# A change to a kernel

A Trainium2 kernel in Tile. Each change is traced through the code before it is run; then its result is given, and at the end why.

## The inputs

From the reference program:

~~~python
kernel_name = 'mk_cond_seq_d1_seqx_r2_4bd396'
~~~

The reference program's inputs, by name, type and shape:

~~~text
x: float32 [8, 1024, 512]
cond_1024: float32 [8, 512]
L0_cond_Wqkv: float32 [512, 1536]
L0_cond_Wproj: float32 [512, 512]
L0_cond_bproj: float32 [512]
L0_cond_W1: float32 [512, 2048]
L0_cond_b1: float32 [2048]
L0_cond_W2: float32 [2048, 512]
L0_cond_b2: float32 [512]
L0_cond_g1: float32 [512]
L0_cond_be1: float32 [512]
L0_cond_g2: float32 [512]
L0_cond_be2: float32 [512]
L0_cond_Wada: float32 [512, 3072]
L0_cond_bada: float32 [3072]
~~~

## The kernel

This version passes the check below. Parts that the changes do not touch are left out, as marked.

~~~python
from contextlib import ExitStack
import concourse.bass as bass
import concourse.tile as tile
from concourse import mybir
from concourse.bass import ts
from concourse.masks import make_causal_mask, make_identity
from concourse._compat import with_exitstack
F32 = mybir.dt.float32
BF16 = mybir.dt.bfloat16
AF = mybir.ActivationFunctionType
ALU = mybir.AluOpType
AX = mybir.AxisListType
PSUM = bass.MemoryType.PSUM
H = 16
EPS = 1e-5
MASKED = -1e30
# ... lines 17 to 36 left out
):
    nc = tc.nc
    B, T, D = x.shape
    HD = W1.shape[1]
    P = 128
    hd = D // H
    scale = float(hd) ** -0.5
    TB = 512
    NTT = TB // P
    NHALF = T // TB
    NC = D // P
    NF = HD // P
    HPG = P // hd
    NMOD = 6 * NC
    NQ = HD // D
    HB = D // 2
    RING = 9
    const = ctx.enter_context(tc.tile_pool(name="const", bufs=1))
    wp = ctx.enter_context(tc.tile_pool(name="wp", bufs=RING))
    kvp = ctx.enter_context(tc.tile_pool(name="kvp", bufs=3))
    act = ctx.enter_context(tc.tile_pool(name="act", bufs=2))
    xrp = ctx.enter_context(tc.tile_pool(name="xrp", bufs=1))
    pp = ctx.enter_context(tc.tile_pool(name="pp", bufs=1))
    rowp = ctx.enter_context(tc.tile_pool(name="rowp", bufs=1))
    tmp = ctx.enter_context(tc.tile_pool(name="tmp", bufs=2))
    small = ctx.enter_context(tc.tile_pool(name="small", bufs=2))
    kept = ctx.enter_context(tc.tile_pool(name="kept", bufs=1, space=bass.MemoryType.DRAM))
    ps_st = ctx.enter_context(tc.tile_pool(name="ps_st", bufs=1, space=PSUM))
    ps_po = ctx.enter_context(tc.tile_pool(name="ps_po", bufs=1, space=PSUM))
    ps_l = ctx.enter_context(tc.tile_pool(name="ps_l", bufs=1, space=PSUM))
    ctx.enter_context(tc.manual_schedule())
    blocks = [(b, h) for b in range(B) for h in range(NHALF)]
    NB = len(blocks)
    now = {"PE": 0.0, "DVE": 0.0, "ACT": 0.0, "POOL": 0.0}
    written, left = {}, {}
    shape = [None]
# ... lines 73 to 76 left out
    table = [None]
    spent = [0.0]
    def due(reads=(), writes=()):
        t = 0.0
        for k in reads:
            t = max(t, written.get(k, 0.0))
# ... lines 83 to 85 left out
    def note(engine, ns, reads=(), writes=(), port=False):
        start = max(now[engine], due(reads, writes))
        if port:
            start = max([start] + [b for a, b in pool_spans if a <= start < b])
        end = start + ns
        now[engine] = end
        if engine == "POOL":
            pool_spans.append((start, end))
            del pool_spans[:-16]
        for k in reads:
            left[k] = max(left.get(k, 0.0), end + SYNC)
        for k in writes:
            written[k] = end + SYNC
        return end
    def note_pe(ns, form, reads=(), writes=()):
        now["PE"] = max(now["PE"], due(reads, writes))
        if shape[0] != form:
            shape[0] = form
            now["PE"] += SWITCH
        note("PE", ns, reads)
        spent[0] += ns
        for k in writes:
            written[k] = now["PE"] + PIPE
    def note_act(ns, func, reads=(), writes=()):
        if func is not None and table[0] != func:
# ... lines 111 to 116 stand in the diff
    margin = [1500]
    def either(out, a, b, op, reads, writes):
        n = 1
        for d in out.shape[1:]:
            n *= d
        on_dve, on_pool = 60 + 1.24 * n, 120 + 2.28 * n
        t = due(reads, writes)
        if max(now["DVE"], t) + on_dve + margin[0] < max(now["POOL"], t) + on_pool:
            nc.vector.tensor_tensor(out, a, b, op)
            note("DVE", on_dve, reads, writes, port=True)
        else:
            nc.gpsimd.tensor_tensor(out, a, b, op)
            note("POOL", on_pool, reads, writes)
    banks = [ps_l.tile([P, TB], F32, tag=f"l{i}", name=f"bank_{i}") for i in range(3)]
    live = [False] * len(banks)
# ... lines 132 to 142 left out
    def copy_out(dst, bank, src, writes=(), last=True):
        key = ("l", bank)
        if sooner([key], writes, 690, 585) == "DVE":
            nc.vector.tensor_copy(dst, src)
            note("DVE", 690, [key], writes)
        else:
            nc.scalar.copy(dst, src)
            note_act(585, None, [key], writes)
        live[bank] = not last
    def combine_out(out, bank, src, other, reads=(), writes=(), op=ALU.add, last=True):
        nc.vector.tensor_tensor(out, src, other, op)
        note("DVE", 690, [("l", bank), *reads], writes)
        live[bank] = not last
    def matmul(ps, lhsT, rhs, start, stop, reads=(), bank=None):
        for j in range(HPG):
            r = slice(j * hd, (j + 1) * hd)
            nc.tensor.matmul(
                ps[r, :], lhsT[:, r], rhs, start=start, stop=stop, skip_group_check=True
            )
        n = 1
        for d in rhs.shape[1:]:
            n *= d
        note_pe(2 * COLUMN * n, "columns", reads, [] if bank is None else [("l", bank)])
# ... lines 166 to 185 left out
    for w in range(1, NB):
        n = w - 1
        m = mlp_steps(n)
        even = blocks[n][1] == 0
        rows_a = [("rows", blocks[n][0], "a")] if even else []
        rows_m = [("rows", blocks[n][0], "m")] if even else []
        own = m[:1] + ([("load_xa", w + 2)] if w + 2 < NB else []) + m[1:3]
        own += [("norm_a", w + 2)] if w + 2 < NB else []
        if w == NB - 1:
# ... lines 195 to 197 left out
        else:
# ... lines 199 to 202 left out
            at = [("at", w + 2)] if w + 2 < NB else []
            if blocks[w][1] == 0:
# ... lines 205 to 210 left out
    n = NB - 1
    plan[NB] = [("load_xr", n), late[0], ("beside", late[1]), ("proj", n), ("mt", n)] + mlp_steps(n)
    kept_sums = {}
    column_source = {"k": (Wqkv, 1), "q": (Wqkv, 0), "v": (Wqkv, 2)}
    def source_of(step):
        kind = step[0]
        if kind == "u":
            return W1, step[-1]
        return column_source[kind]
    ORDER = ("A11", "A12", "S2", "S1", "S3", "S4", "A22")
    DOWN_ORDER = (("A11", "S1"), ("S4", "A12"), ("S2",), ("S3", "A22"))
# ... lines 222 to 228 stand in the diff
        kind = step[0]
        if kind == "mod":
            return [(Wada, step[1], kh, fh) for kh, fh in RAW]
        if kind == "gates":
            return [(Wada, GATES[step[1]][0], kh, fh) for kh, fh in RAW]
        if kind == "beside":
            return pieces_of(step[1])
# ... lines 236 to 243 left out
        if kind == "sums":
            return [(*source_of(step[1:]), kh, fh) for kh, fh in RAW]
        if raw_step(step):
            return []
        if kind in ("k", "q", "v", "u"):
# ... lines 249 to 251 left out
    order = [at for w in range(-1, NB + 1) for step in plan[w] for at in pieces_of(step)]
# ... lines 253 to 256 left out
        parts = sum(8 * MM * len(DOWN_ORDER[step[2]]) for step in plan[w] if step[0] == "d")
        return parts + sum(costs.get(step[0], 0) for step in plan[w])
    ring, used, taken = [], set(), [0]
    def fetch():
        while len(ring) < len(order) and (len(ring) < RING or len(ring) - RING in used):
# ... lines 262 to 266 left out
            w = wp.tile([P, D], F32, tag="w", name=f"w_{i}")
            if len(at) == 4:
                nc.sync.dma_start(w.rearrange("p (k n) -> p k n", n=HB), quarter(*at))
# ... lines 270 to 273 left out
            ring.append(w)
# ... lines 275 to 279 left out
        fetch()
        assert len(ring) > i
        return ring[i]
    def release(*indices):
        used.update(indices)
        fetch()
    def halves(i):
# ... lines 287 to 293 stand in the diff
    for v, n in vecs:
# ... lines 295 to 301 stand in the diff
        for t in range(NTT):
            xt = pool.tile([P, D], F32, tag=tag, name=f"{tag}_{n}_{t}", bufs=NTT)
            nc.sync.dma_start(xt, x[b, h * TB + t * P : h * TB + (t + 1) * P, :])
            tiles.append(xt)
        return tiles
    x_pre = {0: load_x(0, tmp, "hat")}
# ... lines 308 to 331 stand in the diff
    condT = const.tile([P, NC, B], F32, tag="condT", name="condT")
    nc.vector.tensor_copy(condT, pc)
    pcols = banks[1][:, :n_rows]
    nc.tensor.transpose(pcols, rows, ident[:n_rows, :n_rows])
    cols = const.tile([P, n_rows], F32, tag="cols", name="cols")
    nc.vector.tensor_copy(cols, pcols)
    modT = const.tile([P, NMOD, B], F32, tag="modT", name="modT")
    def modulation(i):
        at = take(4)
        part = {kf: halves(j) for kf, j in zip(RAW, at)}
        yield [], [BANK]
        bank = lin_bank()
        pm = banks[bank][:, : NC * B].rearrange("p (c b) -> p c b", b=B)
        for c in range(NC):
            for k in range(NC):
                w = part[k // 2, c // 2][:, k % 2, ts(c % 2, P)]
                matmul(pm[:, c, :], w, condT[:, k, :], k == 0, k == NC - 1, bank=bank)
                note("PE", 90)
                yield [], []
        release(*at)
        combine_out(
            modT[:, ts(i, NC), :],
            bank,
            pm,
            cols[:, O_BADA + i * NC : O_BADA + (i + 1) * NC].unsqueeze(2).to_broadcast([P, NC, B]),
        )
    def half(i, size):
        return slice(i * size, (i + 1) * size)
    def spread(o):
        return cols[:, o : o + NC].unsqueeze(2).to_broadcast([P, NC, B])
    def norm_columns(name, shift_at, gain_at, o_g, o_b):
        gain = const.tile([P, NC, B], F32, tag=f"gain{name}", name=f"gain{name}")
        shift = const.tile([P, NC, B], F32, tag=f"shift{name}", name=f"shift{name}")
        one_plus = small.tile([P, NC, B], F32, tag="onep", name=f"onep{name}")
        nc.vector.tensor_scalar(one_plus, modT[:, ts(gain_at, NC), :], 1.0, None, ALU.add)
        nc.vector.tensor_tensor(gain, one_plus, spread(o_g), ALU.mult)
        nc.vector.tensor_tensor(shift, one_plus, spread(o_b), ALU.mult)
        nc.vector.tensor_tensor(shift, shift, modT[:, ts(shift_at, NC), :], ALU.add)
        return gain, shift
    columns_of = {}
    gate_rows = {}
    kept_rows = {}
    def gates(kind):
        i, bias = GATES[kind]
# ... lines 376 to 384 stand in the diff
        for fh in range(2):
            for k in range(NC):
                if fh + k:
                    yield [], []
                nc.tensor.matmul(
                    ps[:, half(fh, HB)], condT[:, k, :], part[k // 2, fh][:, k % 2, :],
                    start=fh + k == 0, stop=k == NC - 1, skip_group_check=True,
                )
# ... lines 393 to 405 stand in the diff
    jobs = []
    def add_job(job, reads, first=False):
        at = sum(1 for other in jobs if other[2]) if first else len(jobs)
        jobs.insert(at, (job, reads, first))
    def run_jobs(everything=False):
        while jobs and (
            everything or (now["DVE"] <= now["PE"] and due(jobs[0][1]) <= now["PE"])
# ... lines 413 to 415 left out
    def run_pool_jobs(everything=False):
        while pool_jobs and (
            everything or (now["POOL"] <= now["PE"] and due(pool_jobs[0][1]) <= now["PE"])
# ... lines 419 to 422 left out
    def excursion(job, reads, first=False):
        if alone[0]:
            job()
        else:
            excursions.insert(0 if first else len(excursions), (job, reads))
    def run_excursions(limit=None):
        n = len(excursions) if limit is None else min(limit, len(excursions))
# ... lines 430 to 437 left out
    def normalize(tiles, key, sources):
        for t in range(NTT):
            written["hat", key, t] = NEVER
        mv = small.tile([P, NTT, 2], F32, tag="mv", name=f"mv_{key}")
        rstd = small.tile([P, NTT], F32, tag="rstd", name=f"rstd_{key}")
        offset = small.tile([P, NTT], F32, tag="offset", name=f"offset_{key}")
        got = []
        def statistics(t):
            st = small.tile([P, nc.vector.BN_STATS_DIM], F32, tag="st", name=f"st_{key}_{t}")
            nc.vector.bn_stats(st, tiles[t])
            nc.vector.bn_aggr(mv[:, t, :], st)
            note("DVE", 850, [sources[t]], [("mv", key)])
            if t == NTT - 1:
# ... lines 451 to 459 stand in the diff
            for t, xt in enumerate(tiles):
                xh = xt
                if key[0] == "m":
                    xh = tmp.tile([P, D], F32, tag="hat", name=f"xh_{key}_{t}", bufs=NTT)
                if key == "a0" and t % 2:
                    nc.vector.tensor_scalar(
                        xh, xt, rstd[:, t : t + 1], offset[:, t : t + 1], ALU.mult, ALU.add
                    )
                    note("DVE", 700, [("rstd", key)], [("hat", key, t)])
                else:
                    nc.scalar.activation(
                        xh, xt, AF.Identity, bias=offset[:, t : t + 1], scale=rstd[:, t : t + 1]
                    )
                    note_act(800, None, [("rstd", key)], [("hat", key, t)])
                got.append(xh)
            hats[key] = got
        for t in range(NTT):
            add_job(lambda t=t: statistics(t), [sources[t]], key[0] == "m")
    def normalize_tile(xt, key, t, source):
        mv = small.tile([P, 2], F32, tag="mv1", name=f"mv_{key}_{t}")
        rstd = small.tile([P, 1], F32, tag="rstd1", name=f"rstd_{key}_{t}")
        offset = small.tile([P, 1], F32, tag="offset1", name=f"offset_{key}_{t}")
        st = small.tile([P, nc.vector.BN_STATS_DIM], F32, tag="st", name=f"st_{key}_{t}")
# ... lines 483 to 493 stand in the diff
            nc.scalar.activation(xh, xt, AF.Identity, bias=offset, scale=rstd)
            note_act(800, None, [("rstd", key, t)], [("hat", key, t)])
            hats.setdefault(key, []).append(xh)
        return apply
    def modulated(key, gain, shift, b, guards):
        for t in ("B11", "B21", "B22", "T1", "T2", "T3", "T4"):
            written[key, t] = NEVER
        yield [("hat", key, 0), *guards], [BANK]
        got = hats.pop(key)
        xm = act.tile([P, NC, TB], F32, tag="xm", name=f"xm_{key}")
        sums = act.tile([P, 3, 2, HB], F32, tag="t", name=f"t_{key}")
        one, two = slice(0, 2), slice(2, 4)
        left_half, right_half = slice(0, HB), slice(HB, TB)
        part = {
# ... lines 508 to 515 left out
        xm_of[key] = part
        at = {t: (key, t) for t in part}
        for c in range(NC):
# ... lines 519 to 521 left out
            for t in range(NTT):
                if t:
                    yield [("hat", key, t)], []
                nc.tensor.transpose(banks[bank][:, ts(t, P)], got[t][:, ts(c, P)], ident)
                note_pe(TR, "whole", [("hat", key, t)], [("l", bank)])
            writes = [at["B11"], at["T1"]] if c < 2 else [at["B21"], at["B22"]]
            if sooner([("l", bank)], writes, 770, 780) == "DVE":
                nc.vector.tensor_scalar(
                    xm[:, c, :], banks[bank], gain[:, c, b : b + 1], shift[:, c, b : b + 1],
                    ALU.mult, ALU.add,
                )
                note("DVE", 770, [("l", bank)], writes)
            else:
                nc.scalar.activation(
                    xm[:, c, :], banks[bank], AF.Identity,
                    bias=shift[:, c, b : b + 1], scale=gain[:, c, b : b + 1],
# ... lines 538 to 549 left out
        bank = lin_bank()
# ... lines 551 to 555 left out
    qTs, kTs, vs = {}, {}, {}
# ... lines 557 to 562 left out
        at = kept.tile([P, D], F32, tag=f"kept_{LABEL[id(w)]}_{i}_{a}", name=f"kept_{LABEL[id(w)]}_{i}_{a}")
        kept_sums[id(w), i, a] = at
        nc.sync.dma_start(at, piece)
    def weight_sums(step, part):
        w, i = source_of(step)
        stage = act.tile([P, NC, TB], F32, tag="hT", name=f"sums_{step[0]}_{i}", bufs=NQ)
        got = {"A11": part[0, 0], "A12": part[1, 0], "A21": part[0, 1], "A22": part[1, 1]}
        for j, (out, a, b, op) in enumerate(SUMS):
            got[out] = stage[:, j, :].rearrange("p (k n) -> p k n", n=HB)
            nc.gpsimd.tensor_tensor(got[out], got[a], got[b], op)
            keys = [("sums", *step, x) for x in (a, b)]
# ... lines 574 to 578 left out
    def preparation():
        todo = [(w, i) for w in (W1, W2) for i in range(NQ)]
        loaded = []
        def load(w, i):
            stage = act.tile([P, NC, TB], F32, tag="hT", name=f"prep_{LABEL[id(w)]}_{i}", bufs=NQ)
            got = {}
# ... lines 585 to 590 left out
        while loaded:
            if todo:
                load(*todo.pop(0))
            w, i, got, ready = loaded.pop(0)
            if (w is W2, i) == (True, 0):
                written["prepared up"] = 0.0
            for out, a, b, op, name in IN_PLACE:
                yield ready
                keys = [("prep", w is W2, i, a), ("prep", w is W2, i, b)]
# ... lines 600 to 614 left out
    def sum_weights(step):
        at = take(4)
        part = {kf: halves(j) for kf, j in zip(RAW, at)}
# ... lines 618 to 621 left out
    def strassen(step, x, dest, target, row, done):
# ... lines 623 to 631 left out
        def product(a, t, bank=None):
            start = bank is None
            reads = [(x, t)] + ([("sums", *step, a)] if raw and a[0] == "S" else [])
            for i in range(2):
                for k in range(2):
# ... lines 637 to 645 left out
                    first, second = w[a][:, k, :], xm_of[x][t][:, k, :]
# ... lines 647 to 656 left out
        def partial(kind):
            return tmp.tile([P, 2, HB], F32, tag=kind, name=f"{kind}_{name}", bufs=1)
# ... lines 659 to 661 left out
        copy_out(p1, a, blocks_of(a), [k1], last=False)
        before = tail_key[0]
# ... lines 664 to 670 left out
        u2 = partial("u2")
# ... lines 672 to 677 left out
        combine_out(u4, c, blocks_of(c), u2, [k2], [k4], last=False)
        d = yield from product("S3", "T3")
        combine_out(dest(1, 1), d, blocks_of(d), u4, [k4], [target], last=False)
        key = ("tail", *step)
# ... lines 682 to 690 left out
        written[key] = NEVER
# ... lines 692 to 721 left out
    residual, stored = {}, {}
    y_count, y_keys = [0], {}
    def y_key(kind, new=False):
        if kind not in y_keys or new:
# ... lines 726 to 729 left out
    def add_to(xt, other, reads, writes, op=ALU.add):
        either(xt, xt, other, op, [*reads, *writes], writes)
    def project_out(n):
        at = take(NC)
# ... lines 734 to 767 left out
                following = normalize_tile(xt, f"m{n}", t, ("xr", n, t))
# ... lines 769 to 778 left out
            normalize(tiles, f"m{n}", [("xr", n, t) for t in range(NTT)])
# ... lines 780 to 807 left out
    def settle(n, f, t, y, ky):
        c = half(f, HB)
        gate = gate_rows["gm"][:, c].unsqueeze(1).to_broadcast([P, 2, HB])
        keys = [("xr", n, 2 * t), ("xr", n, 2 * t + 1)]
# ... lines 812 to 819 left out
    def down(n, part):
        left_half, right_half = slice(0, HB), slice(HB, TB)
        at = iter(take(NQ * len(DOWN_ORDER[part])))
# ... lines 823 to 834 left out
        def product(operand):
            kh, tokens = places[operand]
            reads = [(n, operand), ("g", n, 2 * kh), ("g", n, 2 * kh + 1)]
            bank = None
            for i in range(NQ):
                p = next(at)
                for k in range(2):
                    c = 2 * i + k
                    hT = hTs[n, 2 * kh + c // NC][:, c % NC, tokens]
                    for m in range(2):
# ... lines 845 to 849 left out
                        matmul(
                            banks[bank][:, ts(m, HB)], hT[:, ts(m, P)], halves(p)[:, k, :],
# ... lines 852 to 854 left out
            return bank, banks[bank].rearrange("p (i n) -> p i n", n=HB)
        def last_product(u3, next_pieces):
            kh, tokens = places["B21"]
            c = half(1, HB)
            gate = gate_rows["gm"][:, c]
            xr = residual[n]
            b, h = blocks[n]
            for m in range(2):
                nc.vector.tensor_tensor(u3[:, m, :], u3[:, m, :], gate, ALU.mult)
                nc.vector.tensor_tensor(xr[:, m, c], xr[:, m, c], u3[:, m, :], ALU.add)
                note("DVE", 800, [key("u3")], [("xr", n, m)])
            for m in range(2):
                yield [(n, "B21")], [BANK]
                bank = lin_bank()
                for i in range(NQ):
                    for k in range(2):
# ... lines 871 to 873 left out
                        hT = hTs[n, 2 * kh + at_q // NC][:, at_q % NC, tokens]
                        matmul(
                            banks[bank][:, :HB], hT[:, ts(m, P)], halves(next_pieces[i])[:, k, :],
                            at_q == 0, at_q == 2 * NQ - 1, [(n, "B21")], bank,
                        )
                y = tmp.tile([P, HB], F32, tag="y", name=f"y_last_{m}")
                nc.vector.tensor_tensor(y, banks[bank][:, :HB], gate, ALU.mult)
                nc.vector.tensor_tensor(xr[:, m, c], xr[:, m, c], y, ALU.add)
                note("DVE", 800, [("l", bank)], [("xr", n, m)])
                live[bank] = False
                r0 = h * TB + m * P
                nc.sync.dma_start(out[b, r0 : r0 + P, :], xr[:, m, :])
            release(*next_pieces)
        def stage(kind, tag, bufs=1):
            return tmp.tile([P, 2, HB], F32, tag=tag, name=f"{kind}_d_{n}", bufs=bufs)
        def key(kind):
            return {"u1": "p1", "u3": "p1", "u5": "u4", "u2": "u2"}.get(kind) or y_key(kind)
# ... lines 891 to 902 stand in the diff
        elif part == 1:
            bank, ps = yield from product("B22")
            got["v3"] = stage("v3", "y", 2)
            y_key("v3", True)
            combine_out(got["v3"], bank, ps, got["u5"], [key("u5")], [key("v3")])
            combine(nc.vector, "B22", "B22", "B12")
            combine(nc.gpsimd, "B11", "B22", "B11")
            bank, ps = yield from product("B21")
            y = stage("y11", "y", 2)
            y_key("y11", True)
            combine_out(y, bank, ps, got["u1"], [key("u1")], [key("y11")])
            combine(nc.gpsimd, "B21", "B21", "B22")
            settle(n, 0, 0, y, key("y11"))
        elif part == 2:
            bank, ps = yield from product("B22")
            u2 = got["u2"] = stage("u2", "u2")
            combine_out(u2, bank, ps, got["u1"], [key("u1")], [key("u2")])
# ... lines 920 to 925 stand in the diff
            u3 = stage("u3", "p1")
            combine_out(u3, bank, ps, u2, [key("u2")], [key("u3")])
            add_to(u5, u3, [key("u3")], [key("u5")])
            settle(n, 1, 1, u5, key("u5"))
            store(n, 1)
            if n == NB - 1:
                yield from last_product(u3, next_pieces=[next(at) for _ in range(NQ)])
                return
            bank, ps = yield from product("B21")
            y = stage("y21", "y", 2)
            y_key("y21", True)
            combine_out(y, bank, ps, u3, [key("u3")], [key("y21")])
# ... lines 938 to 941 left out
    def perform(step):
        kind = step[0]
        if kind == "mod":
            yield from modulation(step[1])
        elif kind == "norm_columns_a":
            columns_of["a"] = norm_columns("a", 0, 1, O_G1, O_BE1)
        elif kind == "gates":
            yield from gates(step[1])
        elif kind == "columns_m":
            columns_of["m"] = norm_columns("m", 3, 4, O_G2, O_BE2)
        elif kind == "load_xa":
            x_pre[step[1]] = load_x(step[1], tmp, "hat")
            written["x", f"a{step[1]}"] = now["PE"] + 6000
        elif kind == "load_xr":
            n = step[1]
            b, h = blocks[n]
            if n == NB - 2:
                xr = kvp.tile([P, NTT, D], F32, tag="kT", name=f"xr_{n}")
            else:
                xr = xrp.tile([P, NTT, D], F32, tag="xr", name=f"xr_{n}")
            residual[n] = xr
            for t in range(NTT):
# ... lines 964 to 1034 left out
        before = spent[0]
        advance(min(threads(), key=lambda thread: wait_of(thread[1])))
# ... lines 1037 to 1069 left out
    groups = [(n, g) for n in range(NB) for g in range(NC)]
    def score_units(n, g):
        h = blocks[n][1]
        whole = [[(qt, kh, 0, TB, g)] for kh in range(h) for qt in range(NTT)]
        for tri in TRIANGLE:
            parts, at = [], 0
            for i in tri:
                w = TB - i * P
                parts.append((NTT - 1 - i, h, at, w, g))
                at += w
            if tri == [2]:
                if g % 2:
                    continue
                parts.append((*parts[0][:2], at, w, g + 1))
            whole.append(parts)
        return [(n, g, parts) for parts in whole]
    def weight_units(n, g):
        h = blocks[n][1]
        whole = [[(k, 0, TB, g)] for k in range(h * NTT)]
        for tri in TRIANGLE:
            parts, at = [], 0
            for i in tri:
                parts.append((h * NTT + i, at, TB - i * P, g))
                at += TB - i * P
            if tri == [2]:
                if g % 2:
                    continue
                parts.append((parts[0][0], at, TB - 2 * P, g + 1))
            whole.append(parts)
        return whole
    units = [u for ng in groups for u in score_units(*ng)]
    first_unit, at_unit = {}, 0
    for ng in groups:
        first_unit[ng] = at_unit
        at_unit += len(score_units(*ng))
    unit_at = [0]
    maxima = {}
    rows_due = []
# ... lines 1108 to 1118 stand in the diff
            if (n, gg) not in maxima:
                maxima[n, gg] = small.tile([P, 2, NTT, HPG], F32, tag="mx", name=f"mx_{n}_{gg}")
        reads = [("qT", n), ("kT", n - h + parts[0][1])]
        if (
            linear_wait() > 3000
            and not any(live)
            and wait_of((reads, ["st"])) > wait_of((reads, [BANK])) + 1000
# ... lines 1126 to 1131 left out
    def scores_by_heads(n, g, parts, reads):
        h = blocks[n][1]
        for some in (range(HPG - 1), range(HPG - 1, HPG)):
            step_aside(reads, [BANK])
            of = {j: lin_bank() for j in some}
            for qt, kh, c0, w, gg in parts:
                for j, bank in of.items():
                    r = slice(j * hd, (j + 1) * hd)
                    nc.tensor.matmul(
                        banks[bank][:, c0 : c0 + w],
                        qTs[n][r, gg, ts(qt, P)],
                        keys_of(n, kh)[r, gg, :w],
                        start=True,
                        stop=True,
                        skip_group_check=True,
# ... lines 1147 to 1166 stand in the diff
        sc = ps_st.tile([P, HPG, TB], F32, tag="st", name=f"sc_{n}_{g}_{parts[0][0]}_{parts[0][1]}")
        for qt, kh, c0, w, gg in parts:
            for j in range(HPG):
                r = slice(j * hd, (j + 1) * hd)
                nc.tensor.matmul(
                    sc[:, j, c0 : c0 + w],
                    qTs[n][r, gg, ts(qt, P)],
                    keys_of(n, kh)[r, gg, :w],
                    start=True,
                    stop=True,
# ... lines 1177 to 1203 stand in the diff
        engine.tensor_copy(high, m)
        engine.tensor_tensor(rest, m, high, ALU.subtract)
        engine.tensor_copy(middle, rest)
        engine.tensor_tensor(low, rest, middle, ALU.subtract)
        for _ in range(4):
            if on_pool:
                note("POOL", 250, [("mx", n, g)], [("rows", n, g)])
            else:
                note("DVE", 180, [("mx", n, g)], [("rows", n, g)], port=True)
        rows_due.append((n, g))
    def maxima_rows():
        while rows_due:
# ... lines 1216 to 1218 left out
            for qt in range(NTT):
                for j in range(HPG):
                    r = slice(j * hd, (j + 1) * hd)
                    nc.tensor.matmul(
                        banks[bank][r, ts(qt, P)], mcols[:, qt, r], ident_b,
                        start=True, stop=True, skip_group_check=True,
                    )
            note_pe(TB * COLUMN / 2, "columns", [("rows", n, g)], [("l", bank)])
            row = tmp.tile([P, TB], BF16, tag="mrow", name=f"mrow_{n}_{g}")
            nc.scalar.copy(row, banks[bank])
            note_act(585, None, [("l", bank)], [("mrow", n, g)])
            live[bank] = False
            m_rows[n, g] = row
    free_p = list(range(3))
    first_end, unadded = (0, NC - 1), []
    outs, totals = {}, {}
    def weights_T(n, g, parts):
        h = blocks[n][1]
        qT = qTs[n]
        reads = [("qT", n), ("kT", n)] + [("mrow", n, gg) for gg in {part[3] for part in parts}]
# ... lines 1239 to 1244 stand in the diff
                nc.tensor.matmul(
# ... lines 1246 to 1263 stand in the diff
                )
            note_pe(2.5 * COLUMN * w, "rows", reads, ["st"])
# ... lines 1266 to 1271 stand in the diff
            for _, c0, _, _ in parts:
                diagonal = pT[:, :, c0 : c0 + P]
                nc.gpsimd.affine_select(
                    diagonal,
                    diagonal,
                    pattern=[[0, HPG], [1, P]],
                    compare_op=ALU.is_ge,
# ... lines 1279 to 1282 left out
                note("POOL", 700, [("p", slot)], [("p", slot)])
        return pT, slot
    def weigh(n, g, parts, pT, slot, last):
        h = blocks[n][1]
        reads = [("p", slot), ("v", n - h + parts[-1][0] // NTT)]
# ... lines 1288 to 1291 left out
        for k, c0, w, _ in parts:
            v = vs[n - h + k // NTT]
            for j in range(HPG):
                r = slice(j * hd, (j + 1) * hd)
                nc.tensor.matmul(
                    po[r, TB - w :],
                    v[:, k % NTT, g * P + j * hd : g * P + (j + 1) * hd],
                    pT[:, j, c0 : c0 + w],
                    start=(k == 0),
                    stop=last,
                    skip_group_check=True,
                )
            note_pe(2 * COLUMN * w, "columns", reads, ["po"])
    def finish(n, g):
# ... lines 1306 to 1309 left out
        bank = lin_bank()
        terms = [(0, TB, acc, slot)] + [(c0, w, pT, slot) for parts, pT, slot in more for _, c0, w, _ in parts]
        for i, (c0, w, term, held) in enumerate(terms):
            for j in range(HPG):
                r = slice(j * hd, (j + 1) * hd)
                nc.tensor.matmul(
                    banks[bank][r, TB - w :], ones[:, :hd], term[:, j, c0 : c0 + w],
                    start=i == 0, stop=i == len(terms) - 1, skip_group_check=True,
                )
            note_pe(2 * COLUMN * w, "columns", [("acc", n, g), ("p", held)], [("l", bank)])
        free_p.extend([slot, *(held for *_, held in more)])
# ... lines 1321 to 1363 stand in the diff
            unadded.append((parts, pT, slot))
            return
        acc, first = totals[n, g]
        for _, c0, w, _ in parts:
            for j in range(HPG):
                into = acc[:, j, TB - w :]
                keys = [("p", slot)], [("acc", n, g), ("p", first)]
                if j % 2 and (n, g) == groups[-1]:
                    nc.vector.tensor_tensor(into, into, pT[:, j, c0 : c0 + w], ALU.add)
                    note("DVE", 150 + 2 * w, *keys, port=True)
                else:
                    nc.gpsimd.tensor_tensor(into, into, pT[:, j, c0 : c0 + w], ALU.add)
                    note("POOL", 230 + 2.07 * w, *keys)
    def attend():
        previous = None
        for n in range(NB):
            h = blocks[n][1]
            slots = []
            mine = sum(exp_need(parts) for g in range(NC) for parts in weight_units(n, g))
            for g in range(NC):
# ... lines 1384 to 1386 left out
                for k in range(n_slots):
                    upto = len(units)
                    if nxt < len(groups):
                        lo, m = first_unit[groups[nxt]], len(score_units(*groups[nxt]))
                        upto = lo + min(m, -(-(k + 2) * m // over))
                        if (n, g) == (0, NC - 1) and k < n_slots - 1:
                            upto = lo + k
                        if k == n_slots - 1 and nxt + 1 < len(groups):
                            upto += max(1, len(score_units(*groups[nxt + 1])) // n_slots)
                    slots.append((g, k, n_slots, upto))
            mine += sum(score_need(*unit) for unit in units[unit_at[0] : slots[-1][3]])
            stream["rate"] = planned_time(n) / mine * (0.7 if n == 0 else 1.0)
            written["free for k", n + 2 if n % 2 else n + 1] = 0.0
            written["free for k", n + 1] = 0.0
            for g, k, n_slots, upto in slots:
# ... lines 1402 to 1419 left out
                while unit_at[0] < upto:
                    ns = score_need(*units[unit_at[0]])
# ... lines 1422 to 1424 left out
                    pace(ns)
                if previous is None:
                    maxima_rows()
        return previous
    def close(n, g, parts, pT, slot, last):
        until(lambda: n - blocks[n][1] + parts[-1][0] // NTT in valued)
        own, other = [[part for part in parts if (part[3] == g) == of] for of in (True, False)]
# ... lines 1432 to 1434 left out
        elif parts[0][0] > 0 and (n, g) != first_end:
            free_p.append(slot)
        if parts[0][0] == 0:
            totals[n, g] = (pT, slot)
            if (n, g) in shared:
# ... lines 1440 to 1442 left out
                if (n, g) != first_end:
                    free_p.append(slot)
# ... lines 1445 to 1448 left out
        scores(*units[unit_at[0]])
        unit_at[0] += 1
    def pace(ns):
        stream["due"] += ns * stream["rate"]
    def exp_need(parts):
        used = parts[-1][1] + parts[-1][2]
# ... lines 1455 to 1461 stand in the diff
        written["attended", n] = NEVER
        written["v done", n] = NEVER
        written["m used", n] = NEVER
        if n > 1:
            written["free for v", n] = NEVER
        if n > 2:
            written["free for k", n] = NEVER
    for t in range(NTT):
        written["att", NB - 1, t] = NEVER
    normalize(x_pre.pop(0), "a0", [("x", "a0")] * NTT)
# ... lines 1472 to 1478 left out
    until(lambda: main[0] is None)
    alone[0] = False
    open_main(range(NB + 1), 1.0)
# ... lines 1482 to 1486 left out
    written["attended", NB - 1] = 0.0
# ... lines 1488 to 1507 left out
_OUTS = [((8, 1024, 512), "float32")]
def kernel(**inputs):
# ... lines 1510 to 1516 left out
    for name in _INS:
        a = _np.ascontiguousarray(inputs[name])
        arrays[f"in_{name}_dram"] = a
        args.append(
            nc.dram_tensor(
# ... lines 1522 to 1524 left out
    for i, (shape, dtype) in enumerate(_OUTS):
        dt = _mybir.dt.from_np(_np.dtype(dtype))
        args.append(nc.dram_tensor(f"out_{i}_dram", shape, dt, kind="ExternalOutput").ap())
# ... lines 1528 to 1530 left out
    got = tuple(r.results[0][f"out_{i}_dram"] for i in range(len(_OUTS)))
    return got[0]
~~~

## The check

Each version is built for the chip and then run in the instruction-level simulator with its race detector on. The run must end, and the outputs must be finite and agree with the reference within bounds. A version can fail by a data race, a semaphore race, a deadlock, NaN or inf, wrong values, a read of memory that it has not written, or a refusal by the build. The simulator fills memory that was never written with NaN and refuses most reads of bytes that still belong to an earlier tile. Tile gives a tile its slot at its first write; tiles of one tag take their slots in the order in which the code first writes them, while other ready work may be reordered; a deadlock over slots is found when the kernel is built. The race detector takes semaphore waits and drains, with what follows from them, as order. Queue order serves between TensorE's matmuls and transposes, except in the row-tile case below; on another engine it does not order a compute instruction's write after an earlier compute instruction's read, whatever the distance. It also counts as data races, when nothing orders them, two engines on one PSUM bank and 32-partition quadrant, reads included; two matmuls from different row tiles of one tiling mode into one bank and quadrant; and two Pool instructions in which different Q7 cores both read or both write the same 16 partitions, the cores being counted from each operand's start partition. A wait on an engine's compute instruction covers its earlier compute instructions. Most reads of SBUF or PSUM bytes last written under another tensor's name are refused, padding included.

## Change 1, to the kernel above

~~~diff
--- before.py
+++ after.py
@@ -111,6 +111,9 @@
             table[0] = func
             ns += TABLE
         note("ACT", ns, reads, writes)
+    def exp_table():
+        if table[0] != "exp":
+            nc.scalar.preload_act_table_set("natural_log_exp_and_others")
     def sooner(reads, writes, dve, act):
         t = due(reads, writes)
         return "DVE" if max(now["DVE"], t) + dve <= max(now["ACT"], t) + act else "ACT"
@@ -222,7 +225,7 @@
     AT = {"A11": (0, 0), "A12": (1, 0), "A22": (1, 1)}
     FULL = {"A11": (0, 0), "A12": (1, 0), "A21": (0, 1), "A22": (1, 1)}
     RAW = ((0, 0), (1, 0), (0, 1), (1, 1))
-    GATES = {"a": (2, bproj), "m": (5, b2)}
+    GATES = {"a": (2, bproj), "m": (5, None)}
     def raw_step(step):
         return step[0] in ("k", "q", "v") and step[1] == 0
     def pieces_of(step):
@@ -287,7 +290,7 @@
         return piece(i).rearrange("p (k n) -> p k n", n=HB)
     cond_sb = tmp.tile([P, TB], F32, tag="y", name="cond_sb")[:B, :]
     nc.sync.dma_start(cond_sb, cond)
-    vecs = [(g1, NC), (be1, NC), (g2, NC), (be2, NC), (bproj, NC), (b2, NC), (b1, NF), (bada, NMOD)]
+    vecs = [(g1, NC), (be1, NC), (g2, NC), (be2, NC), (bproj, NC), (b1, NF), (bada, NMOD)]
     n_rows = sum(n for _, n in vecs)
     rows = tmp.tile([P, TB], F32, tag="y", name="rows")[:n_rows, :P]
     at, r0 = [], 0
@@ -295,7 +298,7 @@
         nc.scalar.dma_start(rows[r0 : r0 + n, :], v.rearrange("(c p) -> c p", p=P))
         at.append(r0)
         r0 += n
-    O_G1, O_BE1, O_G2, O_BE2, O_BPROJ, O_B2, O_B1, O_BADA = at
+    O_G1, O_BE1, O_G2, O_BE2, O_BPROJ, O_B1, O_BADA = at
     def load_x(n, pool, tag):
         b, h = blocks[n]
         tiles = []
@@ -308,24 +311,26 @@
     fetch()
     ident = const.tile([P, P], F32, tag="ident", name="ident")
     make_identity(nc, ident)
-    mask = const.tile([P, 2 * P], F32, tag="mask", name="mask")
-    for i in range(2):
-        make_causal_mask(nc, mask[:, ts(i, P)], MASKED)
+    mask = const.tile([P, TB], F32, tag="mask", name="mask")
+    nc.gpsimd.memset(mask, 0.0)
+    make_causal_mask(nc, mask[:, TB - P :], MASKED)
     eps = const.tile([P, 1], F32, tag="eps", name="eps")
     nc.gpsimd.memset(eps, EPS)
     ones = const.tile([P, P], F32, tag="ones", name="ones")
     nc.gpsimd.memset(ones, 1.0)
     minus_ones = const.tile([P, P], BF16, tag="minus_ones", name="minus_ones")
     nc.gpsimd.memset(minus_ones, -1.0)
+    b2_rows = const.tile([P, 2, HB], F32, tag="b2_rows", name="b2_rows")
+    nc.scalar.dma_start(b2_rows.rearrange("p a n -> p (a n)"), b2.unsqueeze(0).to_broadcast([P, D]))
+    nc.gpsimd.tensor_tensor(b2_rows[:, 1, :], b2_rows[:, 1, :], b2_rows[:, 0, :], ALU.subtract)
     mcols = const.tile([P, NTT, P], BF16, tag="mcols", name="mcols")
     nc.gpsimd.memset(mcols, 0.0)
     ident_b = const.tile([P, P], BF16, tag="ident_b", name="ident_b")
     nc.vector.tensor_copy(ident_b, ident)
     cond_act = tmp.tile([P, TB], F32, tag="top", name="cond_act", bufs=1)[:B, :]
     nc.scalar.activation(cond_act, cond_sb, AF.Silu)
-    warm = const.tile([P, 1], F32, tag="warm", name="warm")
-    nc.scalar.activation(warm, eps, AF.Sqrt)
-    table[0] = "sqrt"
+    exp_table()
+    table[0] = "exp"
     pc = banks[0][:, : NC * B].rearrange("p (c b) -> p c b", b=B)
     for c in range(NC):
         nc.tensor.transpose(pc[:, c, :], cond_act[:, ts(c, P)], ident[:B, :B])
@@ -376,9 +381,10 @@
         at = take(4)
         part = {kf: halves(j) for kf, j in zip(RAW, at)}
         b_gate = tmp.tile([P, D], F32, tag="y", name=f"b_gate_{kind}")[:B, :]
-        b_out = tmp.tile([P, D], F32, tag="y", name=f"b_out_{kind}")[:B, :]
         nc.sync.dma_start(b_gate, bada[i * D : (i + 1) * D].unsqueeze(0).to_broadcast([B, D]))
-        nc.sync.dma_start(b_out, bias.unsqueeze(0).to_broadcast([B, D]))
+        if bias is not None:
+            b_out = tmp.tile([P, D], F32, tag="y", name=f"b_out_{kind}")[:B, :]
+            nc.sync.dma_start(b_out, bias.unsqueeze(0).to_broadcast([B, D]))
         yield [], [BANK]
         bank = lin_bank()
         ps = banks[bank][:B, :]
@@ -393,13 +399,16 @@
                 note_pe(2 * COLUMN * HB, "columns", [], [("l", bank)])
         release(*at)
         combine_out(b_gate, bank, ps, b_gate)
-        nc.vector.tensor_tensor(b_out, b_out, b_gate, ALU.mult)
-        note("DVE", 700, port=True)
-        for name, row in ((f"g{kind}", b_gate), (f"gb{kind}", b_out)):
+        made = [(f"g{kind}", b_gate)]
+        if bias is not None:
+            nc.vector.tensor_tensor(b_out, b_out, b_gate, ALU.mult)
+            note("DVE", 700, port=True)
+            made.append((f"gb{kind}", b_out))
+        for name, row in made:
             kept_rows[name] = kept.tile([B, D], F32, tag=f"kept_{name}", name=f"kept_{name}")
             nc.sync.dma_start(kept_rows[name], row)
     def gate_broadcasts(b, kind):
-        for name in (f"g{kind}", f"gb{kind}"):
+        for name in [name for name in (f"g{kind}", f"gb{kind}") if name in kept_rows]:
             row = rowp.tile([P, D], F32, tag=f"row{name}", name=f"row_{name}_{b}")
             nc.sync.dma_start(row, kept_rows[name][b : b + 1, :].to_broadcast([P, D]))
             gate_rows[name] = row
@@ -451,9 +460,10 @@
                 excursion(root, [("mv", key)])
                 excursion(apply, [("rstd", key)])
         def root():
-            nc.scalar.activation(rstd, mv[:, :, 1], AF.Sqrt, bias=eps)
-            note_act(300, "sqrt", [("mv", key)], [("rstd", key)])
-            nc.vector.reciprocal(rstd, rstd)
+            exp_table()
+            nc.scalar.activation(rstd, mv[:, :, 1], AF.Ln, bias=eps)
+            nc.scalar.activation(rstd, rstd, AF.Exp, scale=-0.5)
+            note_act(500, "exp", [("mv", key)], [("rstd", key)])
             nc.vector.scalar_tensor_tensor(offset, mv[:, :, 0], -1.0, rstd, ALU.mult, ALU.mult)
             note("DVE", 360, [("rstd", key)], [("rstd", key)], port=True)
         def apply():
@@ -483,11 +493,12 @@
         nc.vector.bn_stats(st, xt)
         nc.vector.bn_aggr(mv, st)
         note("DVE", 850, [source], [("mv", key, t)])
-        nc.scalar.activation(rstd, mv[:, 1:2], AF.Sqrt, bias=eps)
-        note_act(300, "sqrt", [("mv", key, t)], [("rstd", key, t)])
+        exp_table()
+        nc.scalar.activation(rstd, mv[:, 1:2], AF.Ln, bias=eps)
+        nc.scalar.activation(rstd, rstd, AF.Exp, scale=-0.5)
+        note_act(500, "exp", [("mv", key, t)], [("rstd", key, t)])
         written["hat", key, t] = NEVER
         def apply():
-            nc.vector.reciprocal(rstd, rstd)
             nc.vector.scalar_tensor_tensor(offset, mv[:, 0:1], -1.0, rstd, ALU.mult, ALU.mult)
             note("DVE", 360, [("rstd", key, t)], [("rstd", key, t)], port=True)
             xh = tmp.tile([P, D], F32, tag="hat", name=f"xh_{key}_{t}", bufs=NTT)
@@ -891,12 +902,11 @@
         got = partials
         if part == 0:
             yield [("g", n, 0), ("g", n, 1), "prepared"], []
-            for i in range(NTT):
-                add_to(residual[n][:, i, :], gate_rows["gbm"], [("row", "gbm")], [("xr", n, i)])
             combine(nc.vector, "B12", "B12", "B11")
             bank, ps = yield from product("B11")
             got["u1"] = stage("p1", "p1")
-            copy_out(got["u1"], bank, ps, [key("u1")])
+            b2_low = b2_rows[:, :1, :].to_broadcast([P, 2, HB])
+            combine_out(got["u1"], bank, ps, b2_low, [], [key("u1")])
             bank, ps = yield from product("B12")
             got["u5"] = stage("p5", "u4")
             copy_out(got["u5"], bank, ps, [key("u5")])
@@ -920,6 +930,7 @@
             v3 = got["v3"]
             add_to(v3, u2, [key("u2")], [key("v3")])
             settle(n, 0, 1, v3, key("v3"))
+            add_to(u2, b2_rows[:, 1:, :].to_broadcast([P, 2, HB]), [], [key("u2")])
         else:
             u2, u5 = got["u2"], got["u5"]
             bank, ps = yield from product("B11")
@@ -1108,11 +1119,6 @@
     m_rows = {}
     def keys_of(n, kh):
         return kTs[n - blocks[n][1] + kh]
-    def diagonals(parts, sc):
-        if parts[-1][4] == parts[0][4]:
-            first, span = parts[0][3] - P, len(parts) * P
-            return span, sc[:, :, first : first + span]
-        return 2 * P, sc.rearrange("p j (a c) -> p j a c", c=2 * P)[:, :, :, P:]
     def scores(n, g, parts):
         h = blocks[n][1]
         for gg in {part[4]: None for part in parts}:
@@ -1147,20 +1153,27 @@
                     )
                 note_pe(2 * COLUMN * w, "rows", reads, [("l", bank) for bank in of.values()])
             for j, bank in of.items():
-                if parts[0][1] == h:
-                    span, place = diagonals(parts, banks[bank].unsqueeze(1))
-                    place = place[:, 0]
-                    shape_of = mask[:, :span]
-                    if len(place.shape) == 3:
-                        shape_of = shape_of.rearrange("p (a c) -> p a c", c=P)
-                    nc.vector.tensor_tensor(place, place, shape_of, ALU.add)
-                    note("DVE", 120 + 1.04 * span, [("l", bank)])
-                for qt, kh, c0, w, gg in parts:
-                    nc.vector.tensor_reduce(
-                        maxima[n, gg][:, kh, qt, j : j + 1], banks[bank][:, c0 : c0 + w], axis=AX.X, op=ALU.max
-                    )
-                    note("DVE", 170 + w, [("l", bank)], [("mx", n, gg)])
+                row_maxima(n, parts, (j, j + 1), banks[bank].unsqueeze(1), [("l", bank)])
                 live[bank] = False
+    def row_maxima(n, parts, heads, sc, keys):
+        h = blocks[n][1]
+        lo, hi = heads
+        for qt, kh, c0, w, gg in parts:
+            mx = maxima[n, gg]
+            if kh < h:
+                nc.vector.tensor_reduce(
+                    mx[:, 0, qt, lo:hi], sc[:, :, c0 : c0 + w], axis=AX.X, op=ALU.max
+                )
+                note("DVE", 170 + 1.04 * (hi - lo) * w, keys, [("mx", n, gg)])
+                continue
+            for j in range(lo, hi):
+                some = sc[:, j - lo, c0 : c0 + w]
+                first = mx[:, 0, qt, j : j + 1] if h and gg == parts[0][4] else MASKED
+                nc.vector.tensor_tensor_reduce(
+                    some, some, mask[:, TB - w :], 1.0, first, ALU.add, ALU.max,
+                    mx[:, 1, qt, j : j + 1],
+                )
+                note("DVE", 80 + 1.04 * w, keys, [("mx", n, gg)])
     def scores_at_once(n, g, parts, reads):
         h = blocks[n][1]
         step_aside(reads, ["st"])
@@ -1177,27 +1190,16 @@
                     skip_group_check=True,
                 )
             note_pe(2 * COLUMN * w, "rows", reads, ["st"])
-        if parts[0][1] == h:
-            span, place = diagonals(parts, sc)
-            shape_of = mask[:, :span].unsqueeze(1)
-            if len(place.shape) == 4:
-                shape_of = shape_of.rearrange("p o (a c) -> p o a c", c=P)
-            nc.vector.tensor_tensor(place, place, shape_of.to_broadcast(place.shape), ALU.add)
-            note("DVE", 165 + 4.16 * span, ["st"])
-        for qt, kh, c0, w, gg in parts:
-            nc.vector.tensor_reduce(
-                maxima[n, gg][:, kh, qt, :], sc[:, :, c0 : c0 + w], axis=AX.X, op=ALU.max
-            )
-            note("DVE", 170 + 4.14 * w, ["st"], [("mx", n, gg)])
+        row_maxima(n, parts, (0, HPG), sc, ["st"])
     def split_maxima(n, g, h):
         mx = maxima.pop((n, g))
-        m = mx[:, 0, :, :]
+        m = mx[:, 1, :, :]
         split = mcols.rearrange("p t (j c) -> p t j c", c=hd)
         high, middle, low = (split[:, :, :, i] for i in range(3))
         rest = small.tile([P, NTT, HPG], F32, tag="rest", name=f"rest_{n}_{g}")
-        if h:
-            nc.vector.tensor_tensor(m, m, mx[:, 1, :, :], ALU.max)
-            note("DVE", 180, [("mx", n, g)], [("mx", n, g)], port=True)
+        if h and g % 2:
+            nc.vector.tensor_tensor(mx[:, 1, 1, :], mx[:, 1, 1, :], mx[:, 0, 1, :], ALU.max)
+            note("DVE", 150, [("mx", n, g)], [("mx", n, g)], port=True)
         ready = due([("mx", n, g)])
         on_pool = max(now["POOL"], ready) + 1000 < max(now["DVE"], ready) + 2200
         engine = nc.gpsimd if on_pool else nc.vector
@@ -1239,6 +1241,18 @@
         step_aside(reads, ["st"])
         st = ps_st.tile([P, HPG, TB], F32, tag="st", name=f"st_{n}_{g}_{parts[0][0]}")
         for k, c0, w, gg in parts:
+            row = m_rows[n, gg]
+            for j in range(HPG):
+                r = slice(j * hd, (j + 1) * hd)
+                nc.tensor.matmul(
+                    st[:, j, c0 : c0 + w],
+                    minus_ones[r, :],
+                    row[r, TB - w :],
+                    start=(c0 == 0),
+                    stop=False,
+                    skip_group_check=True,
+                )
+        for k, c0, w, gg in parts:
             kT = keys_of(n, k // NTT)
             for j in range(HPG):
                 r = slice(j * hd, (j + 1) * hd)
@@ -1246,18 +1260,6 @@
                     st[:, j, c0 : c0 + w],
                     kT[r, gg, ts(k % NTT, P)],
                     qT[r, gg, TB - w :],
-                    start=(c0 == 0),
-                    stop=False,
-                    skip_group_check=True,
-                )
-        for k, c0, w, gg in parts:
-            row = m_rows[n, gg]
-            for j in range(HPG):
-                r = slice(j * hd, (j + 1) * hd)
-                nc.tensor.matmul(
-                    st[:, j, c0 : c0 + w],
-                    minus_ones[r, :],
-                    row[r, TB - w :],
                     start=False,
                     stop=True,
                     skip_group_check=True,
@@ -1266,6 +1268,7 @@
         slot = free_p.pop(0)
         pT = pp.tile([P, HPG, TB], F32, tag=f"p{slot}", name=f"pT_{n}_{g}_{parts[0][0]}")
         used = parts[-1][1] + parts[-1][2]
+        exp_table()
         nc.scalar.activation(pT[:, :, :used], st[:, :, :used], AF.Exp, scale=scale)
         note_act(170 + 3.34 * used, "exp", ["st"], [("p", slot)])
         if parts[0][0] >= h * NTT:
@@ -1321,43 +1324,37 @@
         top = tmp.tile([P, TB], F32, tag="top", name=f"top_{n}_{g}", bufs=1)
         rec = tmp.tile([P, TB], F32, tag="rec", name=f"rec_{n}_{g}", bufs=1)
         kr = "rec"
-        nc.scalar.copy(rec, banks[bank])
-        note_act(585, None, [("l", bank)], [kr])
+        exp_table()
+        nc.scalar.activation(rec, banks[bank], AF.Ln)
+        note_act(585, "exp", [("l", bank)], [kr])
         live[bank] = False
         nc.scalar.copy(top, outs.pop((n, g)))
         note_act(585, None, ["po"], ["top"])
-        part = TB // 4
-        def invert(i):
-            some = rec[:, i * part : (i + 1) * part]
-            nc.vector.reciprocal(some, some)
-            note("DVE", 920, [kr], [kr])
+        def invert(some=slice(0, TB)):
+            exp_table()
+            nc.scalar.activation(rec[:, some], rec[:, some], AF.Exp, scale=-1.0)
+            note_act(170 + 0.84 * (some.stop - some.start), "exp", [kr], [kr])
         if (n, g) == groups[-1]:
             for i in range(NTT):
-                invert(i)
-                some = slice(i * part, (i + 1) * part)
+                some = slice(i * P, (i + 1) * P)
+                invert(some)
                 nc.vector.tensor_tensor(qTs[n][:, g, some], top[:, some], rec[:, some], ALU.mult)
                 note("DVE", 200, [kr, "top"], [("att", n, i)])
             return
         if (n, g) == first_end:
-            for i in range(NTT):
-                invert(i)
+            invert()
             nc.vector.tensor_tensor(qTs[n][:, g, :], top, rec, ALU.mult)
             note("DVE", 700, [kr, "top"], [("att", n)], port=True)
             written["attended", n] = 0.0
             return
-        def quotient():
-            invert(3)
-            if n == NB - 1 and g == NC - 2:
-                nc.vector.tensor_tensor(qTs[n][:, g, :], top, rec, ALU.mult)
-                note("DVE", 700, [kr, "top"], [("att", n)], port=True)
-            else:
-                nc.gpsimd.tensor_tensor(qTs[n][:, g, :], top, rec, ALU.mult)
-                note("POOL", 1285, [kr, "top"], [("att", n)])
-            if g == NC - 1:
-                written["attended", n] = 0.0
-        for i in range(3):
-            add_job(lambda i=i: invert(i), [kr], g == NC - 1)
-        add_job(quotient, [kr], g == NC - 1)
+        invert()
+        if n == NB - 1 and g == NC - 2:
+            nc.vector.tensor_tensor(qTs[n][:, g, :], top, rec, ALU.mult)
+            note("DVE", 700, [kr, "top"], [("att", n)], port=True)
+        else:
+            either(qTs[n][:, g, :], top, rec, ALU.mult, [kr, "top"], [("att", n)])
+        if g == NC - 1:
+            written["attended", n] = 0.0
     shared = {}
     def add_weights(n, g, parts, pT, slot):
         if (n, g) == first_end:
@@ -1455,7 +1452,7 @@
         return 600 + 900 * used / TB
     def score_need(n, g, parts):
         ns = 300 + sum(100 + 2100 * w / TB for _, _, _, w, _ in parts)
-        return ns + (150 + 550 * len(parts) if parts[0][1] == blocks[n][1] else 0)
+        return ns + 200 * len(parts)
     needs = sum(exp_need(parts) for n in range(NB) for g in range(NC) for parts in weight_units(n, g))
     needs += sum(score_need(*unit) for unit in units)
     for n in range(NB):
~~~

### Trace

1. The diff in order.
   - `exp_table` preloads an ACT table set.
   - `GATES["m"]` loses its bias. `vecs` loses `b2`, and the `at` unpacking follows.
   - `mask` becomes [P, 512]. `b2_rows` [P, 2, 256] is new. `warm` goes.
   - `gates` makes `b_out` only with a bias, and `gate_broadcasts` filters on `kept_rows`.
   - rstd becomes Ln then Exp, twice.
   - `down` loses the `gbm` add. `u1` takes b2's low half, and `u2` a correction after part 2.
   - `diagonals` goes. `row_maxima` uses `tensor_tensor_reduce` and a new meaning of `mx`.
   - `weights_T` swaps its two matmul loops.
   - `finish` inverts by Ln/Exp on ACT with no deferred jobs. `score_need` changes.

2. Sizes: x is [8, 1024, 512], so D=512, hd=32, HPG=4, NC=4, TB=512, NTT=4, NHALF=2, HB=256. `vecs` has five 4-row entries, then NF and 24 rows. Eight targets shrink to seven, matching seven vectors.

3. SBUF: `mask` grows by 1 KiB, `b2_rows` adds 2 KiB, and the `rowgbm` tag (2 KiB) is no longer created. Net growth is about 1 KiB. The full total cannot be formed because tiles are left out.

4. Mask alignment. A diagonal part is `(NTT - 1 - i, h, at, w, g)` with w = 512 - 128i. For i=0, qt=3 and w=512; for i=2, qt=1 and w=256; for i=3, qt=0 and w=128. The query block's diagonal is the last 128 columns of the part. `mask[:, TB - w :]` is w wide, zero except for the causal block at its end, so the shapes match and only that block is masked. The memset covers all 512 columns before `make_causal_mask` rewrites the last 128; both come before any reader, and Tile tracks the overlap.

5. Operands of `tensor_tensor_reduce`: `some` is PSUM fp32 [P, w], the mask is SBUF, and the scalar is a float or an SBUF [P,1]. One tensor input comes from PSUM, which is what the Trainium skill permits for VectorE, and the PSUM write is fp32. All partitions start at 0, so no quadrant mismatch arises. In `scores_by_heads`, `banks[bank].unsqueeze(1)` with heads (j, j+1) indexes `j - lo` = 0. The Trainium skill does not describe this instruction's argument order; out, in0, in1, scale, initial, op0, op1, accumulator agrees with every value passed.

6. Is `mx[:, 0]` written before it is read?
   - With h=0, `first` is `MASKED`, plane 0 is never read, and `m = mx[:, 1]`.
   - With h=1, `score_units` puts the four `kh=0` units first. Each writes `mx[:, 0, qt, ...]`, so the group's own diagonal parts read written values.
   - The exception is `tri == [2]`: for even g it also carries g+1, whose `kh=0` units have not run. There `gg == parts[0][4]` is false, so the initial is `MASKED`.
   - That part has qt = 3-2 = 1, and `split_maxima` repairs exactly `mx[:, 1, 1, :]` with plane 0 under `if h and g % 2`. By then the odd group's own `kh=0` units have run. Rows 3, 2 and 0 of an odd group chain through `first`.

   All four rows of plane 1 are therefore complete.

7. `weights_T`. `st[:, j, :]` is 512 fp32, one bank per head, so the four row tiles write different banks. Trip one with c0=0 has start and clears that bank. A later part has start false, finds clear bits and overwrites. Only after every part does the kT loop accumulate with start false. Hence `-m + k·q` is formed in each column. Could the second part meet stale bits? The first part's start cleared the whole 2 KiB bank, and only its own columns were set; the `start=(c0 == 0)` line settles it.

8. b2 algebra in `down`. `u1 = M + b2_low` over [P, 2, 256], with tokens in the middle dim and columns last.
   - y11 = ps + u1 carries the low half, for f=0.
   - u2 = ps + u1 carries low; v3 = ps + u5 carries none. `add_to(v3, u2, ...)` gives low, settled at f=0, t=1.
   - Only then u2 gains `b2_rows[:, 1:]`, which is high minus low after the start-up subtraction, so u2 carries high.
   - u3 = ps + u2 carries high; u5 += u3 carries high once, settled at f=1. y21 = ps + u3 carries it too.
   - In `last_product`, `u3` is gated and added, and the B21 product is gated separately, so high appears once.

   Each quarter receives gm·b2 exactly once, equal to the removed `gbm` add.

9. Order around u2: v3's add reads it, and the correction may go to the other engine through `either`. Both name the same tile, so Tile adds the wait. The step-0 broadcast operand sits in SBUF and is legal on either engine. `b2_rows` is loaded by DMA under its own name, then subtracted in place on Pool, ahead of all uses. `u1` now comes out through `combine_out`, whose default `last=True` frees the bank as `copy_out` did.

10. Gates: `gbm` never enters `kept_rows`, so no row is loaded. The printed reader of `gate_rows["gbm"]` is removed. Whether a hidden line reads it is not visible.

11. Layer-norm root: `Ln(var + eps)` then `Exp(-0.5·)` is 1/sqrt. Both reciprocals are removed, so there is no double inversion. The offset's `scalar_tensor_tensor` still follows the new rstd. The Trainium skill gives `natural_log_exp_and_others` as holding both functions, and measures exp errors up to 165 ULP, about 2e-5. `table[0]` becomes "exp" only after a preload, and other functions reset it in `note_act`.

12. Softmax inverse: sums are at least about 1 since the row maximum is subtracted, and at most about 1024, so ln lies between 0 and 7. Exp of the negative is finite. The bank is read by one ACT Ln into `rec`; later slices work in SBUF.

13. `finish` jobs removed. `quotient` used to be queued, with "attended" set when it was emitted. Now the multiply is emitted at once and `written["attended", n] = 0.0` follows it, so `project_out` code cannot precede it. Does overwriting `qTs[n][:, g, :]` early clobber a pending qT read? `finish` consumes the completed `po`, so group g's `weights_T` matmuls precede it in code, and Tile orders the write after them. `top` and `rec`, with one buffer each, are released sooner than before, which adds no cycle.

14. `score_need` and `note` costs steer emission order and the choice of engine. Apart from the jobs removed from `finish`, each printed emission still waits on the same keys; the left-out thread code cannot be judged.

15. Nothing traced ends in a fault. The riskiest new access is the read of `mx[:, 0, qt, j]`, closed by `if h and gg == parts[0][4] else MASKED` with the repair in `split_maxima`. Remaining doubt is the builder's view of `tensor_tensor_reduce` with a pointer initial value and of the table preload. The forecast is a pass.

Verdict before the run: it passes the check (chance of passing: 80 in 100).

### Result

The version passed the check. It also gave the right result on a Trainium2 chip.

## Why change 1 passed

A near version read memory that it had not written, or went out of bounds:

~~~text
RuntimeError: Attempt to read data for sbuf tensor mx_1_1_2292 (id: 204) accessed memory that's uninitialized
~~~

From that version to this one:

~~~diff
--- before.py
+++ after.py
@@ -1169,5 +1169,5 @@
             for j in range(lo, hi):
                 some = sc[:, j - lo, c0 : c0 + w]
-                first = mx[:, 0, qt, j : j + 1] if h else MASKED
+                first = mx[:, 0, qt, j : j + 1] if h and gg == parts[0][4] else MASKED
                 nc.vector.tensor_tensor_reduce(
                     some, some, mask[:, TB - w :], 1.0, first, ALU.add, ALU.max,
@@ -1198,4 +1198,7 @@
         high, middle, low = (split[:, :, :, i] for i in range(3))
         rest = small.tile([P, NTT, HPG], F32, tag="rest", name=f"rest_{n}_{g}")
+        if h and g % 2:
+            nc.vector.tensor_tensor(mx[:, 1, 1, :], mx[:, 1, 1, :], mx[:, 0, 1, :], ALU.max)
+            note("DVE", 150, [("mx", n, g)], [("mx", n, g)], port=True)
         ready = due([("mx", n, g)])
         on_pool = max(now["POOL"], ready) + 1000 < max(now["DVE"], ready) + 2200
~~~

The weakest place is plane 0 of `mx`, now used as the initial value of the masked maximum. In an h=1 block, `score_units` places a group's four `kh=0` units first, so that group's own diagonal parts read written values. The `tri == [2]` unit of an even group also appends a part for `g + 1`, at qt = 4-1-2 = 1, before that group's `kh=0` units run.

For that part `first = mx[:, 0, qt, j : j + 1] if h and gg == parts[0][4] else MASKED` gives `MASKED`. Later `split_maxima` merges `mx[:, 0, 1, :]` into `mx[:, 1, 1, :]` under `if h and g % 2`.

The near version tested only `if h`. Its message names `mx_1_1`: block 1 is (0, 1), so h=1, and gg=1 is the group appended to g=0's unit. The read met plane 0 before anything wrote it. The deciding rule, from the message and the check, is that unwritten memory may as a rule not be read; the emission order comes from the code. The condition alone, without the merge, would leave the first half's keys out of that row's maximum (not run).

The trace in hindsight. The forecast was right. Step 6 decided it: it found the appended g+1 part, its row qt=1, and both lines that keep it safe. Step 6's list of diagonal parts leans on `TRIANGLE`, which is left out, though the `tri == [2]` branch is printed. Step 10 and parts of steps 13 and 14 rest on left-out lines, and step 5 guessed the argument order of `tensor_tensor_reduce`. The result settles the doubts of step 15: the builder accepts the pointer initial value and the table preload. It also shows that no hidden line breaks on the missing `gbm` row. The chip run gave the right result too.

To carry over. When a reduction starts from an earlier partial result, check for every unit, including those that pack a part of the next group, that the partial is written before that unit, and that any part started from a neutral value is merged later.
